# A change to a kernel

A Trainium2 kernel in raw Bass for eight cores. Each change is traced through the code before it is run; then its result is given, and at the end why.

## The inputs

From the reference program:

~~~python
kernel_name = 'mk_adaln_d1_jaxref_r8_4d2b70'
~~~

The reference program's inputs, by name, type and shape, before any split over the cores:

~~~text
L0_attn_x: float32 [8, 512, 128]
L0_attn_Wqkv: float32 [384, 128]
L0_attn_Wg: float32 [16, 128]
L0_attn_bg: float32 [16]
L0_attn_Wb: float32 [16, 128]
L0_attn_bb: float32 [16]
L0_attn_Wout: float32 [128, 128]
L0_ffn_norm1_w: float32 [128]
L0_ffn_norm2_w: float32 [128]
L0_ffn_wq: float32 [128, 128]
L0_ffn_wk: float32 [128, 128]
L0_ffn_wv: float32 [128, 128]
L0_ffn_wo: float32 [128, 128]
L0_ffn_router_w: float32 [128, 8]
L0_ffn_sh_gate: float32 [128, 256]
L0_ffn_sh_up: float32 [128, 256]
L0_ffn_sh_down: float32 [256, 128]
L0_ffn_e_gate: float32 [8, 128, 256]
L0_ffn_e_up: float32 [8, 128, 256]
L0_ffn_e_down: float32 [8, 256, 128]
L0_c: float32 [8, 128]
L0_wmod: float32 [128, 768]
~~~

## The kernel

This version passes the check below. Parts that the changes do not touch are left out, as marked.

~~~python
from contextlib import ExitStack
import concourse.bass as bass
from concourse import mybir
F32 = mybir.dt.float32
BF16 = mybir.dt.bfloat16
F32R = mybir.dt.float32r
ALU = mybir.AluOpType
ACT = mybir.ActivationFunctionType
AX = mybir.AxisListType.X
AXY = mybir.AxisListType.XY
P = 128
def adaln_block(nc, x, c, wmod, w_in, w_out, biases, w_attn, w_rout, norms, w_experts, out):
    T, D = x.shape
    H = (w_in.shape[1] - 3 * D) // 2
    DH = D // H
    NT = T // P
    E = w_rout.shape[1]
    FF = w_experts.shape[2] // 3
    NF = FF // P
    NE = E + 1
    LN_EPS, RMS_EPS, L2_EPS = 1e-5, 1e-6, 1e-12
    SCALE = float(DH) ** -0.5
    assert D == P and NT * P == T
    NSEG = P // H
    L = T // NSEG
    C = DH
    N = L // C
    R = 2 * DH
    HALF = N // 2
    WARM_START = 10
    WARM_H = 4
    WARM_SCORES = 1
    WARM_NORM = 4
    RHS_AT = 2
    DIAGONALS_AT = 5
    FACTORS_AFTER = (0, 0, 1, 1, 2, 1, 1, 2)
    assert sum(FACTORS_AFTER) == C
    NO = 4
    QPART = (0, 0, 0, 1, 1, 2)
    KPART = (0, 1, 2, 0, 1, 0)
    ROWS = DH * len(QPART)
    MROWS = 3
    NP = H // 2
    HT, TPH = T // 2, NT // 2
    NU = 2 * TPH
    PLACED = 3
    GP = 3
    GC = DH + 1
    NM = NE * NF
    LAG = 8
    NGU = 4
    FIRST_WEIGHED = (4, 7)
    WPARTS = 2
    rows_dram = nc.dram_tensor("score_rows", [2, NP - PLACED, 2, DH, len(QPART), T], BF16, kind="Internal").ap()
    comb_dram = nc.dram_tensor("combine_rows", [2, TPH * E, P], F32, kind="Internal").ap()
    top = ExitStack()
    with top:
        def sem(name):
            return top.enter_context(nc.semaphore(name))
        def sb(name, shape, dt=F32, stack=top):
            return stack.enter_context(nc.sbuf_tensor(name, shape, dt))
        psum = top.enter_context(nc.psum_tensor("psum", [P, 8, 512], F32))
        def bank(i):
            return psum[:, i, :]
# ... lines 65 to 157 left out
        with ExitStack() as gdn:
            def gb(name, shape, dt=F32):
                return sb(name, shape, dt, gdn)
# ... lines 161 to 169 left out
            PPS = sum(N * (C - j) * R for j in range(C))
# ... lines 171 to 198 left out
            TB = C * HALF * R * DH
# ... lines 200 to 204 left out
            SS, SD = (NSEG - 1) * DH * DH, (NSEG - 1) * D
# ... lines 206 to 223 left out
        def fb(name, shape, dt=F32):
            return sb(name, shape, dt, ffn)
# ... lines 226 to 241 left out
        NX = 4
# ... lines 243 to 245 left out
        after = ex[:, :, :, :].rearrange("p b k t -> p (b k t)")
        SL = max(NGU * HT, 2 * 2 * HT)
        sl = after[:, 0:NGU * HT].rearrange("p (b t) -> p b t", t=HT)
        cb = (cb_first, after[:, SL:SL + E * HT].rearrange("p (e t n) -> p e t n", e=E, n=P))
        NH = 32
        hid = fb("hid", [P, NH, HT])
# ... lines 252 to 288 left out
        s_ring = sem("ring_units")
# ... lines 290 to 293 left out
        s_rel_dve = sem("ring_released_dve")
# ... lines 295 to 297 left out
        s_ex = sem("exponentials")
        s_pv = sem("weighted_values")
        s_ct = sem("weighted_values_out")
        s_ctx = sem("context")
# ... lines 302 to 314 left out
        s_sl = sem("silu")
# ... lines 316 to 319 left out
        s_prod = sem("silu_times_up")
# ... lines 321 to 325 left out
        s_fin = sem("block_out")
        s_st = sem("stored")
        s_normw = sem("norm_weights_scaled")
        NWA, NWF = 3, 3
        turns = [(h, p) for h in range(2) for p in range(NP)]
        NW = len(turns)
        groups = []
# ... lines 333 to 338 left out
        TAIL = (("context_rows", 1, 4), ("output_projection", 3, 5), ("residual", 4, 5), ("rms", 5, 6),
# ... lines 340 to 344 left out
        LAST_SLOT = max(at for _, at, _ in TAIL)
        FIRST_TAIL = (NP + 2) * NU + 4
        def tail_at(h, slot):
            return [(kind, h, 0) for kind, *at in TAIL if at[h] == slot]
        def attention_window(w):
            steps = []
            for i in range(NU):
                steps += tail_at(0, w * NU + i - FIRST_TAIL)
                if w + 1 < PLACED and i in (0, 2):
                    steps.append(("place_q" if i == 0 else "place_k", w + 1, 0))
                if i % 2 == 0 and 0 <= w - 3 < NW:
                    steps.append(("values", w - 3, i // 2))
                    if i == 2 and w - 3 == groups[group_of[w - 3]][-1]:
                        steps.append(("weighted", group_of[w - 3], 0))
                if i % 2 == 1 and 0 <= w - 2 < NW:
                    steps.append(("shifted", w - 2, i // 2))
                if i == 2 and 0 <= w - 1 < NW:
                    steps += [("split", w - 1, 0), ("maxima", w - 1, 0)]
                    if w >= 2 and w - 2 < WPARTS * NE:
                        steps.append(("weights_low", (w - 2) // WPARTS, (w - 2) % WPARTS))
                    steps.append(("beside", w - 1, 0))
                if i == 3 and 0 <= w - 3 < NW and w - 3 == groups[group_of[w - 3]][-1]:
                    steps.append(("context", group_of[w - 3], 0))
                if i == 2 and w % WPARTS == 1 and w // WPARTS < NE:
                    steps.append(("weights_high", w // WPARTS, 0))
                if w < NW:
                    steps.append(("scores", w, i))
            return steps
        def expert_steps():
            last = NW - 1
            steps = [("values", last, 0)]
            for slot in range((NW + 2) * NU - FIRST_TAIL, LAST_SLOT + 1):
                steps += tail_at(0, slot)
            steps += [("gate_up", 0, 0), ("values", last, 1), ("weighted", len(groups) - 1, 0), ("silu", 0, 0), ("gate_up", 1, 0), ("silu", 1, 0)]
            weighed = 0
            for u in range(2 * NM + LAG):
                if 2 <= u < 2 * NM:
                    steps += [("gate_up", u, 0), ("silu", u, 0)]
                if u == 2:
                    steps.append(("context", len(groups) - 1, 0))
                steps += tail_at(1, u)
                for h in range(2):
                    late = u - h * NM - FIRST_WEIGHED[h] + 1
                    limit = min(h * NM + NF + max(2 * late, 0), (h + 1) * NM, u)
                    while h * NM <= weighed < limit:
                        if weighed % NM >= NF:
                            steps.append(("weigh", weighed, 0))
                        weighed += 1
                if u >= LAG:
                    steps.append(("down", u - LAG, 0))
                if u - LAG == NM + 1:
                    steps.append(("down_out", 0, 0))
                if u - LAG == NM + 9:
                    steps.append(("block_out", 0, 0))
            return steps + [("down_out", 1, 0), ("block_out", 1, 0)]
        order = [("place_q", 0, 0), ("place_k", 0, 0)]
        for w in range(NW + 2):
            order += attention_window(w)
        left = [step for e in range(NE) for step in [("weights_high", e, 0)] + [("weights_low", e, i) for i in range(WPARTS)] if step not in order]
        order += left
        order += expert_steps()
        readers = {"place_q": (s_rel_act, "place_q"), "place_k": (s_rel_act, "place_k"), "maxima": (s_rel_act, "maxima"),
                   "scores": (s_rel_dve, "scores"), "context": (s_rel_dve, "context"),
                   "context_rows": (s_rel_act, "context_rows"), "output_projection": (s_rel_dve, "residual"),
                   "h2_rows": (s_rel_act, "h2_rows"), "logits": (s_rel_dve, "best_logit"),
                   "combine_rows": (s_rel_dve, "combine_out"), "block_out": (s_rel_dve, "block_out")}
        second_down = ("down", NM, 0)
        ring = [u for u in order if u[0] in readers or u == second_down]
        place_of = {u: i for i, u in enumerate(ring)}
        def released(u):
            reader, kind = readers[u[0]]
            until = order.index((kind, u[1], u[2])) + 1
            kinds = [k for r, k in readers.values() if r is reader]
            return reader, sum(s[0] in kinds for s in order[:until])
        def ring_bank(u):
            return bank(place_of[u] % 3)
        def tiles(h):
            return range(h * TPH, (h + 1) * TPH)
        def half_of(h):
            return slice(h * HT, (h + 1) * HT)
        def head(g):
            return slice(64 * g, 64 * (g + 1))
        block = top.enter_context(nc.Block())
        @block.sync
        def _(sp):
# ... lines 430 to 439 left out
            def store(i, first, n, part, broadcast, ready, value):
                sp.wait_ge(ready, value)
                src = parts[PLACED * 2 * DH:P, i, part:part + 1, :] if broadcast else parts[PLACED * 2 * DH:P, i, part:part + n, :]
                if broadcast and n > 1:
                    src = src.broadcast_to([P - PLACED * 2 * DH, n, T])
                dst = rows_dram[i].rearrange("p g d r t -> (p g d) r t")
                sp.dma_start(dst[:, first:first + n, :], src).then_inc(s_stored[i], 16)
            store(0, 0, 3, 0, True, s_p1, 1)
            store(1, 5, 1, 0, True, s_p1, 2)
# ... lines 449 to 463 left out
            for h in range(2):
# ... lines 465 to 467 left out
                if h:
                    sp.wait_ge(s_pv, 2 * NW)
                spread = comb_dram[h].rearrange("(t e) n -> e t n", e=E)
                per = E // 4
# ... lines 472 to 479 left out
        def _(pool):
            done = [0]
            def link(ins):
                done[0] += 1
                ins.then_inc(s_pch, 1)
                pool.wait_ge(s_pch, done[0])
# ... lines 486 to 494 left out
            pool.wait_ge(s_const, 3 + E)
            def root(s_from, value, src, small, dst, s_to):
                n = dst.shape[1]
                pool.wait_ge(s_from, value)
                link(pool.tensor_tensor(above[:, 0:n], src, eps_wide[:, small, 0:n], ALU.add))
                pool.tensor_tensor(dst, above[:, 0:n], minus_half[:, 0:n], ALU.pow).then_inc(s_to, 1)
# ... lines 501 to 541 left out
            for i, plan in enumerate((QPART, KPART)):
                for r, part in enumerate(plan):
                    dst = place[:, i, part].rearrange("p j (g c) -> p j g c", g=2)[:, :, :, r:ROWS:len(QPART)]
                    pool.tensor_copy(dst, heads).then_inc(s_place, 1)
            for n in range(1, N):
# ... lines 547 to 555 left out
            pool.memset(mpad[:, :, :, :], 0.0).then_inc(s_place, 1)
            pool.wait_ge(s_place, 1 + GP + 2 * len(QPART))
            pool.wait_ge(s_pps, 2)
            link(pool.memset(qs[:, PLACED:NP, :], 0.0))
            link(pool.memset(ks[:, PLACED:NP, :], 1.0))
            pool.sem_inc(s_rows_set, 1)
            root(s_var2, NT, mv[:, :, 1], 0, rstd[:, :], s_rstd2)
            root(s_rms, NT, sums[:, :], 1, rstd_f[:, :], s_rmss)
            def split_maxima(w):
                pool.wait_ge(*released(("scores", w, NU - 1)))
                if w >= 2:
                    pool.wait_ge(s_ring, place_of[("maxima", w - 2, 0)] + 1)
                hi, mid, lo = (mpad[:, w % 2].rearrange("p t (g c) -> p t g c", g=2)[:, :, :, ROWS + i] for i in range(MROWS))
                m, a, b = negm[:, w % 2], mrest[:, w % 2, 0], mrest[:, w % 2, 1]
                link(pool.tensor_copy(hi, m))
                link(pool.tensor_tensor(a, m, hi, ALU.subtract))
                link(pool.tensor_copy(mid, a))
                pool.tensor_tensor(lo, a, mid, ALU.subtract).then_inc(s_mpart, 1)
            def maxima_beside(w):
                h, p = turns[w]
                pool.wait_ge(*released(("maxima", w, 0)))
                if p >= PLACED:
                    pool.wait_ge(s_spread[0], 32)
                pool.tensor_tensor(qs[:, p, half_of(h)], mrows[:, w % 2, :], qs[:, p, half_of(h)], ALU.add).then_inc(s_beside, 1)
            def weights_low(e, i):
                pool.wait_ge(s_whi, e + 1)
                piece = slice(i * 2 * FF // WPARTS, (i + 1) * 2 * FF // WPARTS)
                pool.tensor_tensor(w_lo[:, e, piece], w_raw[:, e % 2, piece], w_hi[:, e, piece], ALU.subtract).then_inc(s_wlo, 1)
            def weigh(u):
                h, e = u // NM, u % NM // NF - 1
                if u % NF == 0 and e % (E // 4) == 0:
                    pool.wait_ge(s_cld[h][e // (E // 4)], 16 * (E // 4))
                pool.wait_ge(s_prod, u + 1)
                pool.tensor_tensor(hid[:, u % NH, :], hid[:, u % NH, :], cb[h][:, e].rearrange("p t n -> p (t n)"), ALU.mult).then_inc(s_wtd[h], 1)
            for kind, a, b in order:
                if kind == "split":
# ... lines 592 to 607 left out
        def _(act):
            act.dma_start(c_col[:, :], c).then_inc(s_c, 16)
            act.dma_start(wmod_sb[:, :], wmod).then_inc(s_c, 16)
            act.wait_ge(s_c, 32)
            act.activation(c_silu[:, :], c_col[:, :], ACT.Silu).then_inc(s_silu, 1)
            act.wait_ge(s_mod, 2)
            act.activation(rows[:, :, :].rearrange("p j d -> p (j d)"), bank(0), ACT.Copy).then_inc(s_rows, 1)
# ... lines 615 to 618 left out
            for g in (0, 2):
                act.wait_ge(s_proj, g + 1)
                src = psum[0:L, 2 * g:2 * g + 2, :]
                act.activation(qkv[:, :, 2 * g:2 * g + 2, :].rearrange("p s g d -> p g s d"),
                               src[:, :, 0:3 * D].rearrange("p g (s d) -> p g s d", s=3), ACT.Copy).then_inc(s_qkv_act, 1)
                act.activation(gates[:, :, 2 * g:2 * g + 2, :].rearrange("p s g d -> p g s d"),
                               src[:, :, 3 * D:3 * D + 2 * H].rearrange("p g (s d) -> p g s d", s=2), ACT.Copy).then_inc(s_qkv_act, 1)
            act.activation(pause[:, :], scale_shift[:, 0:1], ACT.Sigmoid)
            for i in range(2):
# ... lines 628 to 640 left out
            for f in range(2):
# ... lines 642 to 644 left out
                if f == 0:
                    act.activation(sh[:, 1], src[:, 0].rearrange("p k r -> p r k"), ACT.Copy).then_inc(s_tbo, 1)
                lo = 1 - f
                act.activation(sprod[:, at + lo:at + HALF, 0:DH, :, DH], src[:, lo:, :, 0:DH].rearrange("p n k r -> p n r k"), ACT.Copy).then_inc(s_tbo, 1)
                act.wait_ge(s_pps, f + 1)
                act.activation(py[:, at:at + HALF].rearrange("p n i r -> p (n i r)"), bank(2 + f), ACT.Copy).then_inc(s_py, 1)
# ... lines 651 to 657 left out
            def by_token_out(turn, g):
                act.wait_ge(s_t1, turn + 1)
                dst = tok16[:, g // 2, :, :, 4 * (g % 2):4 * (g % 2) + 4].rearrange("t s h r -> t r (s h)")
                act.activation(dst, psum[0:L, g, :].rearrange("t (r c) -> t r c", r=4), ACT.Copy).then_inc(s_tok, 1)
# ... lines 662 to 683 left out
                act.activation(parts[:, i, 0, :], bank(3 + i), ACT.Copy).then_inc(s_p1, 1)
            for i in range(2):
                act.wait_ge(s_rest, i + 1)
                act.activation(parts[:, i, 1, :], rest[:, i, :], ACT.Copy).then_inc(s_p2, 1)
            def placed_q(p):
                u = ("place_q", p, 0)
                act.wait_ge(s_ring, place_of[u] + 1)
                act.activation(qs[:, p, :], ring_bank(u), ACT.Copy).then_inc(s_rel_act, 1)
            def placed_k(p):
                u = ("place_k", p, 0)
                act.wait_ge(s_ring, place_of[u] + 1)
                own = head(0) if p == 0 else slice(0, P)
                act.activation(ks[own, p, :], ring_bank(u)[own], ACT.Identity, bias=ones_rows[own, 0:1]).then_inc(s_rel_act, 1)
            def maxima_out(w):
                u = ("maxima", w, 0)
                act.wait_ge(s_ring, place_of[u] + 1)
                if w >= 2:
                    act.wait_ge(s_beside, w - 1)
                act.activation(mrows[:, w % 2, :], ring_bank(u)[:, 0:HT], ACT.Copy).then_inc(s_rel_act, 1)
            def exponentials(n):
                act.wait_ge(s_x2, n + 1)
                if n >= NX:
                    act.wait_ge(s_pv, n - NX + 1)
                act.activation(ex[:, n % NX], psum[:, 3 + 2 * (n % 2):5 + 2 * (n % 2), :], ACT.Exp, scale=SCALE).then_inc(s_ex, 1)
            def weighted(g):
                if g == len(groups) - 1:
                    act.activation(pause[:, :], eps_wide[:, 0, 0:1], ACT.Silu)
                act.wait_ge(s_pv, 2 * groups[g][-1] + 2)
                if g >= 2:
                    act.wait_ge(s_ring, place_of[("context", g - 2, 0)] + 1)
                act.activation(ct[:, g % 2, :], bank(7)[:, 0:HT], ACT.Copy).then_inc(s_ct, 1)
            def weights_high(e):
                act.wait_ge(s_we[e % 2], 16 * (e // 2 + 1))
                act.activation(w_hi[:, e, :], w_raw[:, e % 2, :], ACT.Copy).then_inc(s_whi, 1)
            def context_rows_out(h):
                u = ("context_rows", h, 0)
                act.wait_ge(s_ring, place_of[u] + 1)
                act.activation(ctxT[:, half_of(h)], ring_bank(u)[:, 0:HT], ACT.Copy).then_inc(s_rel_act, 1)
            def squares(h):
                for tt in tiles(h):
                    act.wait_ge(s_x3, tt + 1)
                    act.activation(t512[:, tt, :], x3[:, tt, :], ACT.Square, accum_out=sums[:, tt:tt + 1]).then_inc(s_rms2, 1)
            def h2_rows_out(h):
                u = ("h2_rows", h, 0)
                act.wait_ge(s_ring, place_of[u] + 1)
                act.activation(h2T[:, half_of(h)], ring_bank(u)[:, 0:HT], ACT.Copy, scale=norm_w[:, 1:2]).then_inc(s_rel_act, 1)
                act.wait_ge(*released(u))
                act.activation(h2_hi[:, half_of(h)], h2T[:, half_of(h)], ACT.Copy).then_inc(s_h2hi, 1)
            def silu(u):
                act.wait_ge(s_gu, u + 1)
                act.activation(sl[:, u % NGU, :], bank(3 + u % NGU)[:, 0:HT], ACT.Silu).then_inc(s_sl, 1)
            for kind, a, b in order:
                if kind == "place_q":
                    placed_q(a)
                elif kind == "place_k":
                    placed_k(a)
                elif kind == "maxima":
                    maxima_out(a)
                elif kind == "shifted":
                    exponentials(2 * a + b)
                elif kind == "weighted":
                    weighted(a)
                elif kind == "weights_high":
                    weights_high(a)
# ... lines 748 to 753 left out
                elif kind == "logits_tanh":
                    act.wait_ge(s_lgm, a + 1)
                    act.activation(th[:, 0], lg_less[:, :], ACT.Tanh, scale=0.5).then_inc(s_lge, 1)
                elif kind == "difference_tanh":
                    act.wait_ge(s_dd, a + 1)
                    act.activation(r1[:, 5, :], r1[:, 4, :], ACT.Tanh, scale=0.5).then_inc(s_de, 1)
                elif kind == "silu":
                    silu(a)
                elif kind == "down_out":
                    act.wait_ge(s_dn, (a + 1) * NM)
                    src = ring_bank(second_down) if a else bank(7)
                    act.activation(dT[:, half_of(a)], src[:, 0:HT], ACT.Copy, scale=gb_col[:, 0:1]).then_inc(s_dT, 1)
        @block.vector
        def _(dve):
            count = [0]
            def link(ins):
                count[0] += 1
                ins.then_inc(s_vch, 1)
                dve.wait_ge(s_vch, count[0])
# ... lines 773 to 805 left out
            for g in (1, 3):
                dve.wait_ge(s_proj, g + 1)
                src = psum[0:L, 2 * g:2 * g + 2, :]
                dve.tensor_copy(qkv[:, :, 2 * g:2 * g + 2, :].rearrange("p s g d -> p g s d"),
                                src[:, :, 0:3 * D].rearrange("p g (s d) -> p g s d", s=3)).then_inc(s_qkv_dve, 1)
                dve.tensor_copy(gates[:, :, 2 * g:2 * g + 2, :].rearrange("p s g d -> p g s d"),
                                src[:, :, 3 * D:3 * D + 2 * H].rearrange("p g (s d) -> p g s d", s=2)).then_inc(s_qkv_dve, 1)
            for i in range(2):
                dve.wait_ge(s_sq, i + 1)
# ... lines 815 to 821 left out
            def decay(k):
                link(dve.tensor_tensor(flat[:, :, k * C:C * C:C + 1], flat[:, :, (k - 1) * C:(C - 1) * C:C + 1], a[:, :, k:C], ALU.mult))
# ... lines 824 to 864 left out
            for n in range(1, N):
                if n in (1, HALF):
                    dve.wait_ge(s_tbo, 2 if n == 1 else 3)
                link(dve.tensor_tensor(sprod[:, n, :, :, 0:DH], sh[:, n].unsqueeze(2).broadcast_to([P, R, DH, DH]),
                                       transfer[n // HALF][:, n % HALF, :, DH:R].unsqueeze(1).broadcast_to([P, R, DH, DH]), ALU.mult))
# ... lines 870 to 888 left out
            def row_of(j):
                return rows[:, j, :].unsqueeze(1).broadcast_to([P, NT, D])
# ... lines 891 to 918 left out
            def values_out(j):
                for tt in range(NT):
                    pairs = v_ext[:, tt].rearrange("p (j g) c -> p j g c", g=2)[:, j:NP:GP, :, GC * j:GC * j + DH]
                    dve.tensor_copy(pairs, bank(5).rearrange("p (t j g d) -> p t j g d", t=NT, g=2, d=DH)[:, tt, j:NP:GP]).then_inc(s_v, 1)
            dve.wait_ge(s_place, 1 + GP + 2 * len(QPART))
            dve.wait_ge(s_vp, 1)
            for j in range(GP - 1):
                values_out(j)
            u = ("place_k", 0, 0)
            dve.wait_ge(s_ring, place_of[u] + 1)
            dve.tensor_scalar(ks[head(1), 0, :], ring_bank(u)[head(1)], ones_rows[head(1), 0:1], None, ALU.add).then_inc(s_k0, 1)
            values_out(GP - 1)
            def row_maximum(w, i):
                u = ("scores", w, i)
                dve.wait_ge(s_ring, place_of[u] + 1)
                if i == 0 and w >= 2:
                    dve.wait_ge(s_mpart, w - 1)
                dve.tensor_reduce(negm[:, w % 2, i // 2, i % 2:i % 2 + 1], ring_bank(u), AX, ALU.max, negate=True).then_inc(s_rel_dve, 1)
            def context(g):
                u = ("context", g, 0)
                h, first = turns[groups[g][0]]
                n = 2 * len(groups[g])
                dve.wait_ge(s_ring, place_of[u] + 1)
                got = ring_bank(u)[:, 0:TPH * 2 * GP * GC].rearrange("p (t h c) -> p t h c", t=TPH, c=GC)[:, :, 0:n]
                link(dve.reciprocal(rc[:, :, 0:n], got[:, :, :, DH]))
                mine = ctx[:, h * TPH:(h + 1) * TPH, 2 * first * DH:(2 * first + n) * DH]
                link(dve.tensor_tensor(mine.rearrange("p t (h d) -> p t h d", d=DH),
                                       got[:, :, :, 0:DH], rc[:, :, 0:n].unsqueeze(3).broadcast_to([P, TPH, n, DH]), ALU.mult))
                dve.sem_inc(s_rel_dve, 1)
                dve.sem_inc(s_ctx, 1)
            def residual(h):
                u = ("output_projection", h, 0)
                dve.wait_ge(s_ring, place_of[u] + 1)
                for tt in tiles(h):
                    at = tt % TPH * D
                    dve.tensor_tensor(x3[:, tt, :], xf[:, tt, :], ring_bank(u)[:, at:at + D], ALU.add).then_inc(s_x3, 1)
                dve.wait_ge(s_x3, (h + 1) * TPH)
                dve.sem_inc(s_rel_dve, 1)
            def rms_scale(h):
                dve.wait_ge(s_rms2s, h + 1)
                for tt in tiles(h):
                    dve.tensor_scalar(xr[:, tt, :], x3[:, tt, :], rstd_f[:, tt:tt + 1], None, ALU.mult).then_inc(s_xr2, 1)
            def h2_rest(h):
                dve.wait_ge(s_h2hi, h + 1)
                dve.tensor_tensor(h2_lo[:, half_of(h)], h2T[:, half_of(h)], h2_hi[:, half_of(h)], ALU.subtract).then_inc(s_h2lo, 1)
            def wide(i):
                return r1[:, i, :].unsqueeze(2).broadcast_to([P, TPH, E])
            def first_of(pick):
                link(dve.tensor_reduce(r1[:, 1, :], pick, AX, ALU.max))
                link(dve.tensor_tensor(pick, pick, wide(1), ALU.is_equal))
            def best_logit(h):
                u = ("logits", h, 0)
                dve.wait_ge(s_ring, place_of[u] + 1)
                lg = ring_bank(u)[:, 0:TPH * E].rearrange("p (t e) -> p t e", t=TPH)
                link(dve.tensor_reduce(r1[:, 1, :], lg, AX, ALU.max))
                link(dve.tensor_tensor(less, lg, wide(1), ALU.subtract))
                dve.sem_inc(s_rel_dve, 1)
            def find_first():
                link(dve.scalar_tensor_tensor(rt[:, 2], less, 0.0, rank[:, :, :], ALU.is_ge, ALU.mult))
                first_of(rt[:, 2])
            def second_logit():
                link(dve.scalar_tensor_tensor(rt[:, 3], rt[:, 2], -3e38, less, ALU.mult, ALU.add))
                link(dve.tensor_reduce(second, rt[:, 3], AX, ALU.max))
                dve.sem_inc(s_lgm, 1)
            def find_second():
                link(dve.tensor_tensor(rt[:, 4], rt[:, 3], second.unsqueeze(2).broadcast_to([P, TPH, E]), ALU.is_equal))
                link(dve.tensor_tensor(rt[:, 4], rt[:, 4], rank[:, :, :], ALU.mult))
            def halves():
                link(dve.tensor_tensor(rt[:, 0], rt[:, 2], rt[:, 4], ALU.add))
                link(dve.tensor_tensor(rt[:, 1], rt[:, 4], rt[:, 2], ALU.subtract))
                link(dve.tensor_scalar(rt[:, 0], rt[:, 0], 0.5, None, ALU.mult))
            def exponents(h):
                dve.wait_ge(s_lge, h + 1)
                link(dve.tensor_scalar(th[:, 1], th[:, 0], -1.0, 1.0, ALU.mult, ALU.add))
                link(dve.reciprocal(th[:, 1], th[:, 1]))
                link(dve.scalar_tensor_tensor(th[:, 2], th[:, 0], 1.0, th[:, 1], ALU.add, ALU.mult))
            def difference():
                link(dve.tensor_reduce(r1[:, 2, :], th[:, 2, 0:TPH * E].rearrange("p (t e) -> p t e", e=E), AX, ALU.add))
                link(dve.reciprocal(r1[:, 2, :], r1[:, 2, :]))
                link(dve.scalar_tensor_tensor(r1[:, 4, :], th[:, 2, TPH * E:], 1.0, r1[:, 2, :], ALU.subtract, ALU.mult))
                dve.sem_inc(s_dd, 1)
            def combine(h):
                dve.wait_ge(s_de, h + 1)
                link(dve.scalar_tensor_tensor(rt[:, 1], rt[:, 1], 0.5, wide(5), ALU.mult, ALU.mult))
                link(dve.tensor_tensor(comb[:, :, :], rt[:, 0], rt[:, 1], ALU.add))
                dve.sem_inc(s_cm, 1)
            def combine_out(h):
                u = ("combine_rows", h, 0)
                dve.wait_ge(s_ring, place_of[u] + 1)
                if h:
                    dve.wait_ge(s_cst, 16)
                link(dve.tensor_copy(combT[:, :], ring_bank(u)[0:TPH * E, 0:P]))
                dve.sem_inc(s_rel_dve, 1)
                dve.sem_inc(s_cmT, 1)
            def product(u):
                dve.wait_ge(s_sl, u + 1)
                if u >= NH:
                    dve.wait_ge(s_dn, u - NH + 1)
                dve.tensor_tensor(hid[:, u % NH, :], bank(3 + u % NGU)[:, HT:2 * HT], sl[:, u % NGU, :], ALU.mult).then_inc(s_prod, 1)
            def weigh(u):
                h, e = u // NM, u % NM // NF - 1
                if u % NF == 0 and e % (E // 4) == 0:
                    dve.wait_ge(s_cld[h][e // (E // 4)], 16 * (E // 4))
                dve.wait_ge(s_prod, u + 1)
                dve.tensor_tensor(hid[:, u % NH, :], hid[:, u % NH, :], cb[h][:, e].rearrange("p t n -> p (t n)"), ALU.mult).then_inc(s_wtd[h], 1)
            def block_out(h):
                u = ("block_out", h, 0)
                dve.wait_ge(s_y0, h + 1)
                dve.wait_ge(s_ring, place_of[u] + 1)
                for tt in tiles(h):
                    at = tt % TPH * P
                    dve.tensor_tensor(x_tok[:, tt, :], x_tok[:, tt, :], ring_bank(u)[:, at:at + P], ALU.add).then_inc(s_fin, 1)
            for kind, a, b in order:
                if kind == "scores":
                    row_maximum(a, b)
                elif kind == "context":
                    context(a)
                elif kind == "residual":
                    residual(a)
# ... lines 1038 to 1055 left out
                elif kind == "difference":
                    difference()
                elif kind == "combine":
                    combine(a)
                elif kind == "combine_out":
                    combine_out(a)
                elif kind == "silu":
                    product(a)
                elif kind == "weigh" and a >= NM:
                    weigh(a)
                elif kind == "block_out":
                    block_out(a)
        @block.tensor
        def _(pe):
            def keep_warm(n, dst, rhs):
                for _ in range(n):
                    pe.matmul(dst, ident[:, :], rhs, start=True, stop=True)
# ... lines 1073 to 1075 left out
            pe.wait_ge(s_silu, 1)
            for i, j in enumerate((0, 1, 5)):
                last = pe.matmul(bank(1)[:, i:i + 1], wmod_sb[:, j * D:(j + 1) * D], c_silu[:, 0:1], start=(i == 0), stop=True, skip_group_check=True)
            last.then_inc(s_mod, 1)
# ... lines 1080 to 1095 left out
            def lanes_of(b, comp):
                for d in range(DH):
                    src = qkv[:, comp].rearrange("p s (h d) -> p d (s h)", d=DH)[:, d, :]
                    last = pe.transpose(bank(b)[:, d * L:(d + 1) * L], src, ident[0:L, 0:L])
                last.then_inc(s_lanes, 1)
# ... lines 1101 to 1106 left out
            def decay_diagonals():
                pe.wait_ge(s_gdiag, 1)
                pe.wait_ge(s_kn, 1)
                pe.wait_ge(s_qraw, 1)
                for f in range(2):
                    pe.matmul(bank(f), ident[:, :], gdiag[:, f * HALF:(f + 1) * HALF].rearrange("p n k r -> p (n k r)"), start=True, stop=False, skip_group_check=True)
# ... lines 1113 to 1118 left out
            def transfer_term(i):
                for f in range(2):
                    pe.wait_ge(s_tb, 2 * i + f + 1)
                    last = pe.matmul(bank(f), ident[:, :], tb[:, f, i].rearrange("p n k r -> p (n k r)"), start=False, stop=(i == C - 1), skip_group_check=True)
                    if i == C - 1:
                        last.then_inc(s_tbs, 1)
            def output_factor(f, j):
                half = slice(f * HALF, (f + 1) * HALF)
                dst = bank(2 + f).rearrange("p (n i r) -> p n i r", n=HALF, r=R)
                pe.wait_ge(s_pp, j + 1)
                pe.matmul(dst[:, :, j:C, :], ident[:, :], pp[j][:, half], start=(j == 0), stop=False, skip_group_check=True)
                if j == C - 1:
                    pe.wait_ge(s_qg, 1)
                    pe.matmul(dst[:, :, :, DH:R], ident[:, :], qg[:, half], start=False, stop=True, skip_group_check=True).then_inc(s_pps, 1)
# ... lines 1133 to 1139 left out
            def own_outputs(f):
                own = py[:, f * HALF:(f + 1) * HALF].rearrange("p n i r -> p (n i) r")
                pe.wait_ge(s_py, f + 1)
                if f == 0:
                    pe.wait_ge(s_amc, 1)
                dst = bank(4 + f).rearrange("p (t r) -> p t r", r=R)
                pe.matmul(dst[:, :, 0:DH], ident[:, :], own[:, :, 0:DH], start=True, stop=False, skip_group_check=True)
                if f == 0:
                    pe.matmul(dst[:, 0:C, DH:R], ident[:, :], own[:, 0:C, DH:R], start=False, stop=False, skip_group_check=True)
            def outputs(n):
                f, at = n // HALF, n % HALF * C
                dst = bank(4 + f).rearrange("p (t r) -> p t r", r=R)[:, at:at + C, :]
                pe.wait_ge(s_op, n)
                for k in range(DH):
                    last = pe.matmul(dst, ident[:, :], oprod[:, n % NO, k], start=False, stop=(k == DH - 1), skip_group_check=True)
                last.then_inc(s_ops_step, 1)
# ... lines 1156 to 1195 left out
            def by_token(b, lhsT, rhs, n=D):
                for tt in range(NT):
                    last = pe.matmul(bank(b)[:, tt * n:(tt + 1) * n], lhsT[:, tt * P:(tt + 1) * P], rhs, start=(tt == 0), stop=True, skip_group_check=True)
                return last
# ... lines 1200 to 1213 left out
            by_token(5, hTf, w_attn_sb[:, 2, :]).then_inc(s_vp, 1)
            def take(u):
                i = place_of[u]
                if i >= 3:
                    pe.wait_ge(*released(ring[i - 3]))
                return ring_bank(u)
            def placement(kind, p):
                i = 0 if kind == "place_q" else 1
                dst = take((kind, p, 0))
                pe.wait_ge(s_p3[i], 1)
                pe.wait_ge(s_place, 1 + GP + 2 * len(QPART))
                for part in range(3):
                    last = pe.matmul(dst, place[:, i, part, p, :], parts[:, i, part, :], start=(part == 0), stop=(part == 2))
                last.then_inc(s_ring, 1)
            def scores(w, i):
                h, p = turns[w]
# ... lines 1230 to 1240 left out
                tt, g = h * TPH + i // 2, i % 2
                pe.matmul(dst, qs[head(g), p, tt * P:(tt + 1) * P], ks[head(g), p, :], start=True, stop=True, tile_position=(64 * g, 0)).then_inc(s_ring, 1)
            def maxima(w):
                dst = take(("maxima", w, 0))
                pe.wait_ge(s_mpart, w + 1)
                for tt in range(TPH):
                    last = pe.matmul(dst[:, tt * P:(tt + 1) * P], mpad[:, w % 2, tt, :], ident_bf[:, :], start=(tt == 0), stop=True, skip_group_check=True)
                last.then_inc(s_ring, 1)
            def shifted(w, j):
                h, p = turns[w]
# ... lines 1251 to 1253 left out
                if n >= 2:
                    pe.wait_ge(s_ex, n - 1)
                elif n == 0:
                    pe.wait_ge(s_v, GP * NT)
# ... lines 1258 to 1263 left out
                last.then_inc(s_x2, 1)
            def values(w, j):
                p = turns[w][1]
                n, g_turns = 2 * w + j, groups[group_of[w]]
                first, final = n == 2 * g_turns[0], n == 2 * g_turns[-1] + 1
                pe.wait_ge(s_ex, n + 1)
                if first and group_of[w]:
                    pe.wait_ge(s_ct, group_of[w])
# ... lines 1272 to 1277 left out
            def contexts(g):
                dst = take(("context", g, 0))
                pe.wait_ge(s_ct, g + 1)
                n = 2 * GP * GC
                for tt in range(TPH):
                    last = pe.matmul(dst[:, tt * n:(tt + 1) * n], ct[:, g % 2, tt * P:(tt + 1) * P], gather[:, :, :, :].rearrange("p j g c -> p (j g c)"),
                                     start=(tt == 0), stop=True, skip_group_check=True)
                last.then_inc(s_ring, 1)
            def transposed(u, src, h):
                dst = take(u)
                for i, tt in enumerate(tiles(h)):
                    last = pe.transpose(dst[:, i * P:(i + 1) * P], src[:, tt, :], ident[:, :])
                last.then_inc(s_ring, 1)
            def projected(u, lhsT, rhs, h, n):
                dst = take(u)
                for i, tt in enumerate(tiles(h)):
                    last = pe.matmul(dst[:, i * n:(i + 1) * n], lhsT[:, tt * P:(tt + 1) * P], rhs, start=(i == 0), stop=True, skip_group_check=True)
                last.then_inc(s_ring, 1)
            def exactly(dst, w, rhs_hi, rhs_lo, start, stop):
                e, columns = w
                pe.matmul(dst, w_hi[:, e, columns], rhs_hi, start=start, stop=False, skip_group_check=True)
                pe.matmul(dst, w_lo[:, e, columns], rhs_hi, start=False, stop=False, skip_group_check=True)
                return pe.matmul(dst, w_hi[:, e, columns], rhs_lo, start=False, stop=stop, skip_group_check=True)
            def weights(u, which):
                at = which * FF + u % NF * P
                return u % NM // NF, slice(at, at + P)
            def gate_up(u):
                h = u // NM
                if u % NM == 0:
                    pe.wait_ge(s_h2lo, h + 1)
                if u < NM and u % NF == 0:
                    pe.wait_ge(s_wlo, WPARTS * (u // NF + 1))
                if u >= NGU:
                    pe.wait_ge(s_prod, u - NGU + 1)
                else:
                    pe.wait_ge(s_ex, 2 * NW - 1 + u // 2)
                dst = bank(3 + u % NGU)
                exactly(dst[:, 0:HT], weights(u, 0), h2_hi[:, half_of(h)], h2_lo[:, half_of(h)], True, True)
                exactly(dst[:, HT:2 * HT], weights(u, 1), h2_hi[:, half_of(h)], h2_lo[:, half_of(h)], True, True).then_inc(s_gu, 1)
            def down(u):
                if u == 0:
                    pe.wait_ge(s_ct, len(groups))
                    pe.wait_ge(s_wd, 16)
                dst = take(second_down) if u == NM else ring_bank(second_down) if u > NM else bank(7)
                if u % NM < NF:
                    pe.wait_ge(s_prod, u + 1)
                else:
                    pe.wait_ge(s_wtd[u // NM], u % NM - NF + 1)
                at = u % NF * P
                pe.matmul(dst[:, 0:HT], w_down[:, u % NM // NF, at:at + P], hid[:, u % NH, :], start=(u % NM == 0), stop=(u % NM == NM - 1), skip_group_check=True).then_inc(s_dn, 1)
                if u == NM:
                    pe.sem_inc(s_ring, 1)
            for kind, a, b in order:
                u = (kind, a, b)
                if kind in ("place_q", "place_k"):
                    placement(kind, a)
                elif kind == "scores":
                    scores(a, b)
                elif kind == "maxima":
                    maxima(a)
                elif kind == "shifted":
                    shifted(a, b)
                elif kind == "values":
                    values(a, b)
                elif kind == "context":
                    contexts(a)
                elif kind == "context_rows":
# ... lines 1345 to 1352 left out
                elif kind == "logits":
                    pe.wait_ge(*released(("h2_rows", a, 0)))
                    projected(u, h2T, w_rout_sb[:, :], a, E)
                elif kind == "combine_rows":
                    pe.wait_ge(s_cm, a + 1)
                    pe.transpose(take(u)[0:TPH * E, 0:P], comb[:, :, :].rearrange("p t e -> p (t e)"), ident[:, :]).then_inc(s_ring, 1)
                elif kind == "gate_up":
                    gate_up(a)
                elif kind == "down":
                    down(a)
                elif kind == "block_out":
                    pe.wait_ge(s_dT, a + 1)
                    dst = take(u)
                    for i, tt in enumerate(tiles(a)):
                        last = pe.transpose(dst[:, i * P:(i + 1) * P], dT[:, tt * P:(tt + 1) * P], ident[:, :])
                    last.then_inc(s_ring, 1)
NCORES = 8
def build(nc, shapes):
    args = [nc.dram_tensor(name, shape, F32, kind="ExternalInput").ap() for name, shape in shapes]
    out = nc.dram_tensor("out", shapes[0][1], F32, kind="ExternalOutput").ap()
    adaln_block(nc, *args, out)
def kernel(L0_attn_x, L0_attn_Wqkv, L0_attn_Wg, L0_attn_bg, L0_attn_Wb, L0_attn_bb, L0_attn_Wout,
# ... lines 1375 to 1379 left out
    def arr(a):
        return np.ascontiguousarray(a)
    x = arr(L0_attn_x)
    D = x.shape[2]
    H = L0_attn_Wg.shape[0]
    w_in = arr(np.concatenate([arr(L0_attn_Wqkv), arr(L0_attn_Wg), arr(L0_attn_Wb)], axis=0).T)
    biases = arr(np.tile(np.stack([arr(L0_attn_bg), arr(L0_attn_bb)], axis=1), (P // H, 1)))
# ... lines 1387 to 1403 left out
~~~

## The check

Each version is built for the chip and then run in the instruction-level simulator with its race detector on. The run must end, and the outputs must be finite and agree with the reference within bounds. A version can fail by a data race, a semaphore race, a deadlock, NaN or inf, wrong values, a read of memory that it has not written, or a refusal by the build. The simulator fills memory that was never written with NaN and refuses most reads of bytes that still belong to an earlier tile.

## Change 1, to the kernel above

~~~diff
--- before.py
+++ after.py
@@ -49,6 +49,7 @@
     NM = NE * NF
     LAG = 8
     NGU = 4
+    EARLY = 2
     FIRST_WEIGHED = (4, 7)
     WPARTS = 2
     rows_dram = nc.dram_tensor("score_rows", [2, NP - PLACED, 2, DH, len(QPART), T], BF16, kind="Internal").ap()
@@ -369,13 +370,15 @@
                     steps.append(("weights_high", w // WPARTS, 0))
                 if w < NW:
                     steps.append(("scores", w, i))
+                if w == NW + 1 and 0 < i <= EARLY:
+                    steps.append(("early_gate_up", i - 1, 0))
             return steps
         def expert_steps():
             last = NW - 1
             steps = [("values", last, 0)]
             for slot in range((NW + 2) * NU - FIRST_TAIL, LAST_SLOT + 1):
                 steps += tail_at(0, slot)
-            steps += [("gate_up", 0, 0), ("values", last, 1), ("weighted", len(groups) - 1, 0), ("silu", 0, 0), ("gate_up", 1, 0), ("silu", 1, 0)]
+            steps += [("values", last, 1), ("weighted", len(groups) - 1, 0), ("early_silu", 0, 0), ("early_silu", 1, 0)]
             weighed = 0
             for u in range(2 * NM + LAG):
                 if 2 <= u < 2 * NM:
@@ -407,7 +410,7 @@
                    "scores": (s_rel_dve, "scores"), "context": (s_rel_dve, "context"),
                    "context_rows": (s_rel_act, "context_rows"), "output_projection": (s_rel_dve, "residual"),
                    "h2_rows": (s_rel_act, "h2_rows"), "logits": (s_rel_dve, "best_logit"),
-                   "combine_rows": (s_rel_dve, "combine_out"), "block_out": (s_rel_dve, "block_out")}
+                   "combine_rows": (s_rel_dve, "combine_out"), "early_gate_up": (s_rel_dve, "early_silu"), "block_out": (s_rel_dve, "block_out")}
         second_down = ("down", NM, 0)
         ring = [u for u in order if u[0] in readers or u == second_down]
         place_of = {u: i for i, u in enumerate(ring)}
@@ -729,9 +732,9 @@
                 act.activation(h2T[:, half_of(h)], ring_bank(u)[:, 0:HT], ACT.Copy, scale=norm_w[:, 1:2]).then_inc(s_rel_act, 1)
                 act.wait_ge(*released(u))
                 act.activation(h2_hi[:, half_of(h)], h2T[:, half_of(h)], ACT.Copy).then_inc(s_h2hi, 1)
-            def silu(u):
+            def silu(u, src):
                 act.wait_ge(s_gu, u + 1)
-                act.activation(sl[:, u % NGU, :], bank(3 + u % NGU)[:, 0:HT], ACT.Silu).then_inc(s_sl, 1)
+                act.activation(sl[:, u % NGU, :], src[:, 0:HT], ACT.Silu).then_inc(s_sl, 1)
             for kind, a, b in order:
                 if kind == "place_q":
                     placed_q(a)
@@ -757,8 +760,10 @@
                 elif kind == "difference_tanh":
                     act.wait_ge(s_dd, a + 1)
                     act.activation(r1[:, 5, :], r1[:, 4, :], ACT.Tanh, scale=0.5).then_inc(s_de, 1)
+                elif kind == "early_silu":
+                    silu(a, ring_bank(("early_gate_up", a, 0)))
                 elif kind == "silu":
-                    silu(a)
+                    silu(a, bank(3 + a % NGU))
                 elif kind == "down_out":
                     act.wait_ge(s_dn, (a + 1) * NM)
                     src = ring_bank(second_down) if a else bank(7)
@@ -1010,11 +1015,11 @@
                 link(dve.tensor_copy(combT[:, :], ring_bank(u)[0:TPH * E, 0:P]))
                 dve.sem_inc(s_rel_dve, 1)
                 dve.sem_inc(s_cmT, 1)
-            def product(u):
+            def product(u, src):
                 dve.wait_ge(s_sl, u + 1)
                 if u >= NH:
                     dve.wait_ge(s_dn, u - NH + 1)
-                dve.tensor_tensor(hid[:, u % NH, :], bank(3 + u % NGU)[:, HT:2 * HT], sl[:, u % NGU, :], ALU.mult).then_inc(s_prod, 1)
+                dve.tensor_tensor(hid[:, u % NH, :], src[:, HT:2 * HT], sl[:, u % NGU, :], ALU.mult).then_inc(s_prod, 1)
             def weigh(u):
                 h, e = u // NM, u % NM // NF - 1
                 if u % NF == 0 and e % (E // 4) == 0:
@@ -1059,8 +1064,12 @@
                     combine(a)
                 elif kind == "combine_out":
                     combine_out(a)
+                elif kind == "early_silu":
+                    product(a, ring_bank(("early_gate_up", a, 0)))
+                    dve.wait_ge(s_prod, a + 1)
+                    dve.sem_inc(s_rel_dve, 1)
                 elif kind == "silu":
-                    product(a)
+                    product(a, bank(3 + a % NGU))
                 elif kind == "weigh" and a >= NM:
                     weigh(a)
                 elif kind == "block_out":
@@ -1301,7 +1310,7 @@
             def weights(u, which):
                 at = which * FF + u % NF * P
                 return u % NM // NF, slice(at, at + P)
-            def gate_up(u):
+            def gate_up(u, dst):
                 h = u // NM
                 if u % NM == 0:
                     pe.wait_ge(s_h2lo, h + 1)
@@ -1309,9 +1318,8 @@
                     pe.wait_ge(s_wlo, WPARTS * (u // NF + 1))
                 if u >= NGU:
                     pe.wait_ge(s_prod, u - NGU + 1)
-                else:
-                    pe.wait_ge(s_ex, 2 * NW - 1 + u // 2)
-                dst = bank(3 + u % NGU)
+                if EARLY <= u < EARLY + NGU:
+                    pe.wait_ge(s_ex, 2 * NW - 1 + u % NGU // 2)
                 exactly(dst[:, 0:HT], weights(u, 0), h2_hi[:, half_of(h)], h2_lo[:, half_of(h)], True, True)
                 exactly(dst[:, HT:2 * HT], weights(u, 1), h2_hi[:, half_of(h)], h2_lo[:, half_of(h)], True, True).then_inc(s_gu, 1)
             def down(u):
@@ -1356,8 +1364,11 @@
                 elif kind == "combine_rows":
                     pe.wait_ge(s_cm, a + 1)
                     pe.transpose(take(u)[0:TPH * E, 0:P], comb[:, :, :].rearrange("p t e -> p (t e)"), ident[:, :]).then_inc(s_ring, 1)
+                elif kind == "early_gate_up":
+                    gate_up(a, take(u))
+                    pe.sem_inc(s_ring, 1)
                 elif kind == "gate_up":
-                    gate_up(a)
+                    gate_up(a, bank(3 + a % NGU))
                 elif kind == "down":
                     down(a)
                 elif kind == "block_out":
~~~

### Trace

1. The diff, in order:
 - `EARLY = 2` is added.
 - `attention_window` appends `("early_gate_up", i - 1, 0)` in window NW+1 for i = 1, 2.
 - `expert_steps` drops `gate_up` and `silu` 0 and 1, and places `early_silu` 0 and 1 after `weighted` of the last group.
 - `readers` gains `early_gate_up: (s_rel_dve, "early_silu")`, so both units join the three-bank ring (banks 0 to 2).
 - `silu(u, src)` and `product(u, src)` take their bank as an argument. ACT and DVE gain `early_silu` branches, and DVE adds `wait_ge(s_prod, a + 1)` and `sem_inc(s_rel_dve, 1)`.
 - `gate_up(u, dst)` replaces the `else` wait with one for `EARLY <= u < EARLY + NGU`.
 - PE's new branch is `gate_up(a, take(u))` followed by `pe.sem_inc(s_ring, 1)`.

2. Sizes. D = P = 128. `FACTORS_AFTER` has eight entries and sums to C = DH = 8, so H = 16, NP = 8 and NW = 16. Score tiles fill a 512-column bank, so T = 512, NT = 4, TPH = 2, NU = 4 and HT = 256. Window NW+1 is w = 17, and FIRST_TAIL = 44. The early units stand at tail slots 25 and 26. The lines that form `groups` and most of `TAIL` are left out.

3. Do the fixed banks 3 to 6 keep their guards? Units 0 and 1 no longer use them. Unit 2 takes bank 5 and unit 3 bank 6: s_ex >= 31 + 1 = 32. Unit 4 takes bank 3 and unit 5 bank 4: s_ex >= 31 + 0. `exponentials(n)` reads banks 3, 4 for even n and 5, 6 for odd n. So n = 30 is covered by count 31 and n = 31 by count 32. Unit 6 reuses bank 5 under `s_prod >= 3`, after product 2. The banks are safe.

4. Could `sl` overwrite exponentials? `sl` covers 4·256 = 1024 elements of `ex`, that is slot 0. ACT reaches `early_silu` after `weighted(last)`, which waits `s_pv >= 2*15 + 2 = 32`, after every `values`. Later, silu 4 writes sl[0] once s_gu reaches 5; gate_up 4 had waited s_prod >= 1, hence product 0 has read sl[0]. Closed.

5. Are the early operands written? `gate_up(0)` waits `s_h2lo >= 1` and `s_wlo >= 2`. Pool writes w_lo after s_whi, and its pieces for e = 0 come in windows 2 and 3. Every matmul operand therefore has a writer with a wait. The slot of the first half's `h2_rest` is left out; if it lay after slot 25 there could be a stall, but nothing printed says so.

6. Is the ring bank free when written and freed when read? `take` waits for `released(ring[k-3])`. ACT reads columns 0:256 after s_gu, and DVE reads 256:512 after s_sl, so the two engines do not read together. DVE waits `s_prod >= a + 1` before incrementing s_rel_dve, so the release follows the product's completion. `released` counts `early_silu` once for each unit, as the code increments it. That side is exact.

7. Can release cause a deadlock? Early units hold places k and k+1 until `early_silu`, which follows values(15,1) on ACT through s_pv. A ring unit at k+3 placed before values(15,1) would wait for ever. In window 17 there are no scores, and no maxima since w-1 = 16. Context for a group ending at turn 14 would need a group boundary there; groups of GP = 3 per half would end at 15. Any late tail units are in the left-out list. The printed lines give no cycle.

8. Now `pe.sem_inc(s_ring, 1)`. The last matmul of `gate_up` carries `.then_inc(s_gu, 1)`, so the ring increment is a separate instruction with no wait before it. All other printed ring increments but one ride on a matmul. The Trainium skill's PSUM page states that a sequencer-only increment waits only for earlier instructions to be dispatched, not completed, and that TensorE's queue is 64 deep. Its own readers use s_gu, so the early products do not depend on it. But s_ring is a counter shared by all ring units: could it pay for an earlier unit?

9. Take the preceding unit, at place k-1. Its reader waits `s_ring >= k`. That count should come from the k-1 unit's matmul finishing. The early increment at place k is one more increment of the same semaphore; if it fires while that matmul is in flight, the count k is met early and the bank is read unfinished.

10. Which unit is k-1, and does a wait order it? With groups of three within each half, turn 13 ends a group and `context` for it is issued at w = 16, i = 3. Absent later tail units this is k-1; maxima(15) is k-2 and scores(15,3) is k-3. Its last matmul has `then_inc(s_ring, 1)`, and DVE's `context(g)` waits `s_ring >= place + 1`.

11. PE's printed waits from there to the early increment: values(14,0) waits s_ex >= 29 and s_ct for group 5; shifted(15,0) waits s_ex >= 29; `take` waits for the release of place k-3; `gate_up(0)` waits s_h2lo >= 1 and s_wlo >= 2. The s_ex and s_ct increments come from ACT work that does not read this context. In that layout the k-3 release precedes the context read in DVE's order. s_h2lo orders it only if `h2_rest(0)` follows that context on DVE, which the unseen slots would have to provide. A later tail unit, such as logits or combine_rows, would put the same question to its own reader.

12. Does the existing `second_down` increment settle this? It has the same form, but PE first waits `s_prod >= 23`, in `gate_up(26)` just before `down(NM)`. DVE's product 22 follows the DVE tail readers of the second half, and ACT's silu 22 follows the ACT ones. So earlier ring units have been read before that increment. The early units have no equivalent, since their product comes much later. The pattern was copied without the wait that made it safe.

13. Early unit 1 adds a second bare increment. Between the two, values(14,1) waits s_ex >= 30, again no proof that the k-1 matmul has completed. The hazard window can therefore extend to two increments. Later ring readers still need their own matmul increments, since their counts include both early increments.

14. Weighing: bank guards, aliases, accumulation and releases close. The open fault is s_ring: a wait for an earlier ring unit can be met by a sequencer increment not ordered after that unit's matmul. It would be met as a semaphore race before any value is compared. The doubt is in the omitted tail slots, in the partly omitted shifted and values, and in whether PE's separate increment is treated as following completions. The forecast is a semaphore race.

Verdict before the run: it fails with a semaphore race (chance of passing: 36 in 100).

### Result

The version failed with a semaphore race.

~~~text
SemaphoreRace: PE (I-2644) increments semaphore 192:ring_units from 96 to 97 and is not ordered after DVE (I-1489)'s wait for it >= 95, which can be met by PE (I-2619) (incremented it to 95) and also by this update: on hardware the wait may pass after either.
~~~

## Trying a fix

Steps 8 and 9 found this fault. PE I-2644 is the bare `pe.sem_inc(s_ring, 1)`, raising `ring_units` from 96 to 97. DVE I-1489 waits for 95, owed by PE I-2619. The increment must follow completion, so it needs a wait on the unit's own `s_gu`.

~~~diff
--- before.py
+++ after.py
@@ -1367,4 +1367,5 @@
                 elif kind == "early_gate_up":
                     gate_up(a, take(u))
+                    pe.wait_ge(s_gu, a + 1)
                     pe.sem_inc(s_ring, 1)
                 elif kind == "gate_up":
~~~

The last matmul of `gate_up(a)` raises `s_gu` to a + 1 and completes after every earlier matmul. With the wait, both early ring increments follow the increments that older waits counted. The wait needs nothing beyond matmuls already issued, so it adds no cycle, and no count changes. What remains is a second fault in the left-out tail slots, or a detector that does not carry earlier matmul completions through `s_gu`. Chance of passing: 85 in 100.

The patched version passed the check.

The run confirms that ordering each early `pe.sem_inc(s_ring, 1)` behind the unit's own `s_gu` count clears the race, with no deadlock; it was not run on a chip. The patch cures the fault and keeps the whole change. It gives up issuing PE's later work while an early unit's last matmul is in flight. "The increment must follow completion, so it needs a wait on the unit's own `s_gu`" is too strong: an increment riding on that matmul, with the `s_gu` counts adjusted, would also be ordered, and so would one that is ordered after the older waits themselves, as at `second_down`.

## Why change 1 failed

The deciding rule is the PSUM page's: an increment by the sequencer alone follows the dispatch of earlier instructions, not their completion. Before the change, the ring increments attached to matmuls were safe because the TensorE page says MATMULs complete in program order. The bare one for `second_down` was protected by `s_prod >= 23`, for which `gate_up(26)` waits just before `down(NM)`. By the PSUM page a chip could read a partial bank too; not run.

The trace in hindsight. The forecast was right, by the real cause. Steps 8, 9 and 11 decided it and hold, step 11 but for its k-3 release, which rests on step 10's layout.

Step 10, "Absent later tail units this is k-1; maxima(15) is k-2", rested on left-out slots. If the reported increment belongs to early unit 0, then k = 96 and place 94, which is k-2, has a DVE waiter. ACT reads maxima, so that conditional layout likely does not hold. Whether the waiter is `context` or a tail reader stays open.

Recounted and right: s_ex 31 and 32, s_pv 32, slots 25 and 26. The result settles step 11's doubt: no unseen line orders the increment. Step 7's deadlock doubt is settled by the patched version, which leaves the order and `take` as they were.

To carry over. When a new unit joins a shared ring counter through a separate increment after a matmul, check every earlier wait on that counter, not only the new unit's own readers: the PSUM page says the increment can fire before the matmuls ahead of it complete. For each such wait that does not count it, the increment must be ordered after the wait or after the increments that the wait counted; either is enough.
